# Layer-1 edge loop: the logit offset moves from the Vector engine to the Scalar engine, with `cosb` double-buffered

A Trainium2 kernel in raw Bass, reviewed for correctness before it was run.

## The reference

~~~python
import numpy as np
import jax
import jax.numpy as jnp
def _softmax(x, axis=-1):
    return jax.nn.softmax(x, axis=axis)
def _gelu(x):
    return jax.nn.gelu(x, approximate=True)
def _silu(x):
    return jax.nn.silu(x)
def _sigmoid(x):
    return jax.nn.sigmoid(x)
def _layernorm(x, axis=-1, eps=1e-05):
    m = jnp.mean(x, axis=axis, keepdims=True)
    v = jnp.var(x, axis=axis, keepdims=True)
    return (x - m) / jnp.sqrt(v + eps)
def _scatter_add(tgt, idx, src, axis=0):
    return tgt.at[idx].add(src)
def _segment_sum(src, seg, n):
    return jax.ops.segment_sum(src, seg, n)
kernel_name = 'mk_gnn_preln_d2_gnn_r16_19786e'
def setup_inputs(seed: int=0):
    np.random.seed(seed)
    _w = jnp.asarray
    def _rec_inputs():
        import jax
        import jax.numpy as jnp
        _gk = jax.random.key(seed)
        x = -0.0001978 + 0.9998 * jax.random.normal(jax.random.fold_in(_gk, 1), (6250, 128), jnp.float32)
        _s = jax.random.randint(jax.random.fold_in(_gk, 2), (100000,), 0, 6250, jnp.int32)
        _d = jax.random.randint(jax.random.fold_in(_gk, 3), (100000,), 0, 6250, jnp.int32)
        _loop = jnp.arange(6250, dtype=jnp.int32)
        src = jnp.concatenate([_s, _d, _loop])
        dst = jnp.concatenate([_d, _s, _loop])
        _o = jnp.argsort(dst, stable=True)
        src = src[_o]
        dst = dst[_o]
        return (x, src, dst)
    x, src, dst = _rec_inputs()
    def _L0_gnn_setup():
        import jax, jax.numpy as jnp
        import numpy as np
        N_NODES = 3125
        N_EDGES = 50000
        D_MODEL = 128
        N_HEAD = 8
        key = jax.random.key(seed)
        k_e, k_x, k_q, k_k, k_v = jax.random.split(key, 5)
        bound = float(np.sqrt(6.0 / (D_MODEL + D_MODEL)))
        return {'edge_index': jax.random.randint(k_e, (2, N_EDGES), 0, N_NODES, dtype=jnp.int64), 'embeds': jax.random.normal(k_x, (N_NODES, D_MODEL), dtype=jnp.float32), 'Wq': jax.random.uniform(k_q, (D_MODEL, D_MODEL), jnp.float32, -bound, bound), 'Wk': jax.random.uniform(k_k, (D_MODEL, D_MODEL), jnp.float32, -bound, bound), 'Wv': jax.random.uniform(k_v, (D_MODEL, D_MODEL), jnp.float32, -bound, bound), 'gamma': jnp.ones((D_MODEL,), jnp.float32), 'beta': jnp.zeros((D_MODEL,), jnp.float32), 'n_head': N_HEAD}
    _L0_gnn_all = _L0_gnn_setup()
    _L0_gnn_in = {k: v for k, v in _L0_gnn_all.items() if k in ('Wq', 'Wk', 'Wv', 'gamma', 'beta')}
    del _L0_gnn_all
    def _L1_gnn_setup():
        import jax, jax.numpy as jnp
        import numpy as np
        N_NODES = 2500
        N_EDGES = 40000
        D_FEAT = 128
        key = jax.random.key(seed)
        k1, k2, k3, k4 = jax.random.split(key, 4)
        x = jax.random.normal(k1, (N_NODES, D_FEAT), dtype=jnp.float32)
        beta = jax.random.uniform(k2, (1,), dtype=jnp.float32)
        row = jax.random.randint(k3, (N_EDGES,), 0, N_NODES)
        col = (row + 1 + jax.random.randint(k4, (N_EDGES,), 0, N_NODES - 1)) % N_NODES
        edge_index = jnp.stack([row, col]).astype(jnp.int64)
        return {'x': x, 'beta': beta, 'edge_index': edge_index}
    _L1_gnn_all = _L1_gnn_setup()
    _L1_gnn_in = {k: v for k, v in _L1_gnn_all.items() if k in ('beta',)}
    del _L1_gnn_all
    return {'x': x, 'src': src, 'dst': dst, 'L0_gnn_Wq': _L0_gnn_in['Wq'], 'L0_gnn_Wk': _L0_gnn_in['Wk'], 'L0_gnn_Wv': _L0_gnn_in['Wv'], 'L0_gnn_gamma': _L0_gnn_in['gamma'], 'L0_gnn_beta': _L0_gnn_in['beta'], 'L1_gnn_beta': _L1_gnn_in['beta']}
def reference(x, src, dst, L0_gnn_Wq, L0_gnn_Wk, L0_gnn_Wv, L0_gnn_gamma, L0_gnn_beta, L1_gnn_beta):
    import jax
    import jax.numpy as jnp
    def _L0_gnn_ref(edge_index, embeds, Wq, Wk, Wv, gamma, beta, n_head):
        import jax, jax.numpy as jnp
        import numpy as np
        N_NODES = 3125
        N_EDGES = 50000
        D_MODEL = 128
        N_HEAD = 8
        rows, cols = (edge_index[0], edge_index[1])
        nvar, d_model = embeds.shape
        evar = rows.shape[0]
        hd = d_model // n_head
        rowE = embeds[rows]
        colE = embeds[cols]
        qE = (rowE @ Wq).reshape(evar, n_head, hd)
        kE = (colE @ Wk).reshape(evar, n_head, hd)
        vE = (colE @ Wv).reshape(evar, n_head, hd)
        att = jnp.einsum('ehd,ehd->eh', qE, kE)
        att = jnp.clip(att, -10.0, 10.0)
        expAtt = jnp.exp(att)
        attNorm = jax.ops.segment_sum(expAtt, rows, num_segments=nvar)[rows]
        att = expAtt / (attNorm + 1e-08)
        resE = (att[..., None] * vE).reshape(evar, d_model)
        res = jax.ops.segment_sum(resE, rows, num_segments=nvar)
        res = res + embeds
        mean = jnp.mean(res, axis=-1, keepdims=True)
        var = jnp.mean(jnp.square(res - mean), axis=-1, keepdims=True)
        res = (res - mean) * jax.lax.rsqrt(var + 1e-06) * gamma + beta
        return res
    def _L1_gnn_ref(x, beta, edge_index):
        import jax, jax.numpy as jnp
        import numpy as np
        N_NODES = 2500
        N_EDGES = 40000
        D_FEAT = 128
        num_nodes = x.shape[0]
        row, col = (edge_index[0], edge_index[1])
        loop = jnp.arange(num_nodes, dtype=row.dtype)
        row = jnp.concatenate([row, loop])
        col = jnp.concatenate([col, loop])
        norm = jnp.linalg.norm(x, axis=1)
        alpha = jnp.sum(x[row] * x[col], axis=1) / (norm[row] * norm[col])
        alpha = alpha * beta[0]
        amax = jax.ops.segment_max(alpha, row, num_segments=num_nodes)
        alpha = jnp.exp(alpha - amax[row])
        denom = jax.ops.segment_sum(alpha, row, num_segments=num_nodes)
        alpha = alpha / denom[row]
        out = jax.ops.segment_sum(alpha[:, None] * x[col], row, num_segments=num_nodes)
        return out
    edge_index = jnp.stack([src, dst])
    h = jnp.maximum(_layernorm(x, axis=-1), 0.0)
    x = x + _L0_gnn_ref(edge_index, h, L0_gnn_Wq, L0_gnn_Wk, L0_gnn_Wv, L0_gnn_gamma, L0_gnn_beta, 8)
    h = jnp.maximum(_layernorm(x, axis=-1), 0.0)
    x = x + _L1_gnn_ref(h, L1_gnn_beta, edge_index)
    return x
_drawn_inputs = setup_inputs
def setup_inputs(seed=0):
    import zlib
    import numpy as np
    out = dict(_drawn_inputs(seed))
    spreads = {'L0_gnn_gamma': (1.0, 0.2), 'L0_gnn_beta': (0.0, 0.1)}
    factors = {}
    for name, (base, spread) in spreads.items():
        noise = np.random.default_rng([zlib.crc32(name.encode()), seed]).standard_normal(out[name].shape)
        drawn = base * np.exp(spread * noise) if base else spread * noise
        out[name] = jnp.asarray(drawn.astype(out[name].dtype))
    for name, factor in factors.items():
        out[name] = (out[name] * factor).astype(out[name].dtype)
    return out
~~~

## The kernel before

This version passed the check below.

Parts that the change does not touch are left out, as marked.

~~~python
import concourse.bass as bass
from concourse import mybir
from contextlib import ExitStack
P = 128
N = 6250
D = 128
HEADS = 8
HD = D // HEADS
E = 206250
NBLK = (N + P - 1) // P
NPAD = NBLK * P
NBUK = NBLK + 1
TAIL = N - (NBLK - 1) * P
LASTB = NBLK - 1
STEP = 10
CHUNK = 90
SPC = CHUNK // STEP
PLACED_AT, FLIP_AT, SIGN_AT, START_AT, STAGE_AT, ROWS_AT, ADDR_AT, HOT_AT, ROWI_AT = 3, 6, 1, 4, 8, 8, 8, 1, 13
CROW = CHUNK * NBUK // 9
NCHUNK = 18
COLS = NCHUNK * CHUNK
LASTROW = E - (P - 1) * COLS
PAD_SRC = P * NBLK
BATCH = 5
BATCHES = CHUNK // BATCH
BRING = 6
GT = 4
GE = GT * P
ROW = GT
CG = (P * CHUNK + NBUK * (ROW - 1) + ROW * P - 1) // (ROW * P)
ALL_ROWS = (E + NCHUNK * NBLK * (ROW - 1)) // ROW
GROUPS = (ALL_ROWS + NBLK * (P - 1)) // P
ROOM = GROUPS + NCHUNK * CG
NT = GT * GROUPS
PACK = 256
# ... lines 36 to 39 left out
TW = D + 2
QKV_TILES = 4
# ... lines 42 to 44 left out
ALU = mybir.AluOpType
ACT = mybir.ActivationFunctionType
AX_X = mybir.AxisListType.X
# ... lines 48 to 63 left out
def sort_and_project(nc, mem, dram, ins):
    src, dst, x, wq, wk, wv, gamma, beta, cos_beta = ins
    with ExitStack() as ctx:
        def sb(name, shape, dt=f32):
            return ctx.enter_context(nc.sbuf_tensor(name, shape, dt))
        def sem(name):
            return ctx.enter_context(nc.semaphore(name))
        iota, ident, x_sb, q_sb = mem["iota"], mem["ident"], mem["x"], mem["q"]
        h_sb = mem["h"][:, 0:NBLK * D].rearrange("p (t f) -> p t f", f=D)
        slots, loc_f, blkid, gb_sb, cb_sb = mem["slots"], mem["loc"], mem["blkid"], mem["gb"], mem["cb"]
        PS = mem["psum"]
        ends = sb("ends", [P, 2 * COLS], i32)
# ... lines 76 to 489 left out
        def _(dve):
# ... lines 491 to 516 left out
            dve.wait_ge(s_dst, 32)
            link(ts(pk_f[:, :], dst_i[:, :], float(PACK), 1.0, ALU.mult, ALU.add))
            tt(pk_f[:, :], pk_f[:, :], scratch, ALU.add).then_inc(s_packed, 1)
            dve.wait_ge(s_packed, 1)
            B = slice(0, NBUK)
            by_chunk = "p (k c) -> p k c"
            dve.wait_ge(s_cntb, 16)
            link(nc.vector.reduce_sum(rows[B, :], cnt[B, :].rearrange(by_chunk, c=CHUNK), AX_X))
            link(ts(n_i[B, 0, :], rows[B, :], float(ROW - 1), None, ALU.add))
            link(ts(n_i[B, 1, :], n_i[B, 0, :], ROW.bit_length() - 1, None, lsr))
            nc.vector.tensor_copy(rows[B, :], n_i[B, 1, :]).then_inc(s_gcount, 1)
            dve.wait_ge(s_gcount, 1)
            link(nc.vector.reduce_sum(bk[B, 0:1], rows[B, :], AX_X))
            link(ts(bk_i[B, 0:1], bk[B, 0:1], float(P - 1), None, ALU.add))
            link(ts(bk_i[B, 1:2], bk_i[B, 0:1], 7, None, lsr))
            nc.vector.tensor_copy(bk[B, 1:2], bk_i[B, 1:2]).then_inc(s_gcount, 1)
            link(nc.vector.memset(off[B, :], 0.0))
            link(nc.vector.tensor_tensor_scan(off[B, :], cnt[B, :], off[B, :], 0.0, ALU.add, ALU.add))
            link(tt(off[B, :], off[B, :], cnt[B, :], ALU.subtract))
            link(nc.vector.memset(delta[B, :], 0.0))
            link(nc.vector.tensor_tensor_scan(before[B, :], rows[B, :], delta[B, :], 0.0, ALU.add, ALU.add))
            link(tt(before[B, :], before[B, :], rows[B, :], ALU.subtract))
            dve.wait_ge(s_base, 1)
            link(nc.vector.tensor_copy(bk[B, 2:3], base_ps))
            link(nc.vector.tensor_copy(first[B, :], first_ps))
            ts(edge[B, :], first[B, :], -1.0, 0.5, ALU.mult, ALU.add).then_inc(s_edge, 1)
            off_k = off[B, :].rearrange(by_chunk, c=CHUNK)
            link(stt(step_d[B, :].unsqueeze(2), first[B, :].unsqueeze(2), float(ROW), off_k[:, :, 0:1],
                     ALU.mult, ALU.subtract))
            tt(off_k, off_k, over(step_d[B, :], CHUNK), ALU.add).then_inc(s_off, 1)
            link(ts(bk[B, 3:4], bk[B, 2:3], float(P), None, ALU.mult))
            link(stt(delta[B, :], before[B, :], bk[B, 3:4], first[B, :], ALU.add, ALU.subtract))
            stt(delta[B, :], delta[B, :], keep[B, :], room[B, :], ALU.mult, ALU.add).then_inc(s_delta, 1)
            ts(ge[0:NBLK, :], iota_g[0:NBLK, :], bk[0:NBLK, 2:3], None, ALU.is_ge).then_inc(s_ge, 1)
            dve.wait_ge(s_offT, 1)
# ... lines 552 to 572 left out
            dve.wait_ge(s_gid, 1)
            link(ts(gid[:, :], gid_ps, -1.0, None, ALU.add))
            link(nc.vector.tensor_copy(blkid[:, :], gid[:, :]))
            def hot_of(t, r):
# ... lines 577 to 579 left out
            def pick(t, r, m):
# ... lines 581 to 585 left out
                tt(ranked[:, k, :].rearrange("p (b c) -> p b c", c=STEP),
                   rank_ps[k].rearrange("p (b c) -> p b c", c=STEP),
                   hot[:, r, :, m * STEP:(m + 1) * STEP], ALU.mult).then_inc(s_ranked, 1)
            def total(t, r, m):
                k, q = (SPC * r + m) % 2, SPC * (2 * t + r) + m
# ... lines 591 to 597 left out
            def split(t, r):
# ... lines 599 to 608 left out
                nc.vector.tensor_copy(part_f[:, r, :], pos_r[:, :]).then_inc(s_split, 1)
                tt(place_f[:, r, :], pos_g[:, :], pos_s[:, :], ALU.add).then_inc(s_split, 1)
            def addresses(t, r):
                ch = 2 * t + r
                dve.wait_ge(s_rowsread, ch + 1)
                tt(row_i[:, 0, :], row_f[:, :], rho[:, :], ALU.add).then_inc(s_rowi, 1)
                dve.wait_ge(s_rowi, 3 * ch + 1)
                ts(row_i[:, 1, :], row_i[:, 0, :], P - 1, None, ALU.bitwise_and).then_inc(s_rowi, 1)
# ... lines 617 to 619 left out
                stt(addr[:, r, :], row_i[:, 1, :], float(ROOM), row_i[:, 2, :],
                    ALU.mult, ALU.add).then_inc(s_addr, 1)
            def chunk(t, r):
                ch, following, next_but_one = 2 * t + r, after(t, r, 1), after(t, r, 2)
# ... lines 624 to 655 left out
            link(nc.vector.reduce_sum(stat[:, 0, :], x_sb[:, :, :], AX_X))
            link(nc.vector.tensor_scalar(stat[:, 0, :], stat[:, 0, :], 1.0 / D, None, ALU.mult))
            nc.vector.tensor_tensor(h_sb[:, :, :], x_sb[:, :, :], over(stat[:, 0, :], D), ALU.subtract).then_inc(s_xc, 1)
            dve.wait_ge(s_sq, 1)
            link(nc.vector.reduce_sum(stat[:, 1, :], q_sb[:, :, :], AX_X))
            nc.vector.tensor_scalar(stat[:, 1, :], stat[:, 1, :], 1.0 / D, 1e-5, ALU.mult, ALU.add).then_inc(s_var, 1)
            dve.wait_ge(s_std, 1)
            link(nc.vector.reciprocal(stat[:, 3, :], stat[:, 2, :]))
            link(nc.vector.tensor_tensor(h_sb[:, :, :], h_sb[:, :, :], over(stat[:, 3, :], D), ALU.mult))
            nc.vector.tensor_scalar(h_sb[:, :, :], h_sb[:, :, :], 0.0, None, ALU.max).then_inc(s_h, 1)
            for b in range(NBLK):
# ... lines 667 to 669 left out
            link(nc.vector.tensor_scalar(loc_f[:, :].bitcast(i32), slots[:, :], PACK - 1, None, ALU.bitwise_and))
            link(nc.vector.tensor_scalar(loc_f[:, :], loc_f[:, :].bitcast(i32), -1.0, None, ALU.add))
            link(nc.vector.tensor_scalar(slots[:, :], slots[:, :], PACK.bit_length() - 1, None,
                                         ALU.logical_shift_right))
# ... lines 674 to 699 left out
def layer0_edges(nc, mem, dram):
    with ExitStack() as ctx:
        def sb(name, shape, dt=f32):
            return ctx.enter_context(nc.sbuf_tensor(name, shape, dt))
        def sem(name):
            return ctx.enter_context(nc.semaphore(name))
# ... lines 706 to 708 left out
        PS = mem["psum"]
        G = sb("kv_rows", [P, RING0, GT, 2 * D])
# ... lines 711 to 727 left out
        s_q = sem("s_q0")
        s_prod = sem("s_prod0")
        s_red = sem("s_red0")
        s_clip = sem("s_clip0")
# ... lines 732 to 758 left out
            walk(act, step, RING0, drain=0)
        @block.tensor
        def _(pe):
            def step(i, u, t):
                if inside(i + 1):
                    blk = block_of(pe, blkid, i + 1)
                    pe.wait_ge(s_hotT, i + 2)
                    need(pe, s_prod, i)
                    for j in range(GT):
                        last = nc.tensor.matmul(Q_ps[(u + 1) % 2][:, j * P:(j + 1) * P],
                                                hotT[:, (u + 1) % 2, j * P:(j + 1) * P],
                                                q_sb[:, ds(blk, 1), :].rearrange("p o f -> p (o f)"),
                                                start=True, stop=True)
                    last.then_inc(s_q, 1)
                if inside(i + 2):
                    pe.wait_ge(s_hot, i + 3)
                    need(pe, s_hotT, i + 1)
                    for j in range(GT):
                        last = nc.tensor.transpose(T_ps[u % 2][:, j * P:(j + 1) * P],
                                                   hot[:, (u + 2) % RING0, j * P:(j + 1) * P], ident[:, :])
                    last.then_inc(s_T, 1)
                if inside(i - 1):
                    pe.wait_ge(s_vx, i)
                    need(pe, s_acc, i - 2)
                    for j in range(GT):
                        last = nc.tensor.matmul(S_ps[(u + 1) % 2], hot[:, (u - 1) % RING0, j * P:(j + 1) * P],
                                                vx[:, (u + 1) % 2, j, :], start=(j == 0), stop=(j == GT - 1))
                    last.then_inc(s_sum, 1)
            walk(pe, step, RING0, drain=1)
        @block.vector
        def _(dve):
            nc.vector.memset(acc[:, :], 0.0).then_inc(s_zero, 1)
            dve.wait_ge(s_zero, 1)
            def step(i, u, t):
                if inside(i + 2):
                    need(dve, s_sum, i + 3 - RING0)
                    nc.vector.tensor_tensor(hot[:, (u + 2) % RING0, :].rearrange("p (j n) -> p j n", n=P),
                                            over(loc_f[:, ds(GT * (i + 2), GT)], P), under(iota[:, :], GT),
                                            ALU.is_equal).then_inc(s_hot, 1)
                if inside(i):
                    dve.wait_ge(s_gat[u], 16 * GT * (t + 1))
                    dve.wait_ge(s_q, i + 1)
                    need(dve, s_red, i)
                    nc.vector.tensor_tensor(prod[:, :].rearrange("p (j f) -> p j f", f=D),
                                            Q_ps[u % 2].rearrange("p (j f) -> p j f", f=D),
                                            G[:, u, :, 0:D], ALU.mult).then_inc(s_prod, 1)
                if inside(i - 2):
                    blk = block_of(dve, blkid, i - 2)
                    dve.wait_ge(s_sum, i - 1)
                    need(dve, s_acc, i - 2)
                    rows = acc[:, ds(blk * AW0, AW0)]
                    nc.vector.tensor_tensor(rows, rows, S_ps[u % 2], ALU.add).then_inc(s_acc, 1)
                if inside(i):
                    dve.wait_ge(s_prod, i + 1)
                    nc.vector.reduce_sum(att[:, u % 2, :],
                                         prod[:, :].rearrange("p (a d) -> p a d", d=HD), AX_X).then_inc(s_red, 1)
                if inside(i - 1):
                    dve.wait_ge(s_ex, i)
                    need(dve, s_sum, i - 2)
                    v = vx[:, (u + 1) % 2, :, :]
                    nc.vector.tensor_tensor(v[:, :, 0:D].rearrange("p j (h d) -> p j h d", d=HD),
                                            G[:, (u - 1) % RING0, :, D:2 * D].rearrange("p j (h d) -> p j h d", d=HD),
                                            v[:, :, D:AW0].unsqueeze(3).broadcast_to((P, GT, HEADS, HD)),
                                            ALU.mult).then_inc(s_vx, 1)
                if inside(i):
                    dve.wait_ge(s_red, i + 1)
                    need(dve, s_ex, i - 1)
                    nc.vector.tensor_scalar(clip[:, u % 2, :], att[:, u % 2, :], -10.0, 10.0,
                                            ALU.max, ALU.min).then_inc(s_clip, 1)
            walk(dve, step, RING0, drain=2)
def between_layers(nc, mem, dram):
    with ExitStack() as ctx:
        def sb(name, shape, dt=f32):
            return ctx.enter_context(nc.sbuf_tensor(name, shape, dt))
        def sem(name):
            return ctx.enter_context(nc.semaphore(name))
        x_sb, q_sb, gb, cb = mem["x"], mem["q"], mem["gb"], mem["cb"]
        h_sb = mem["h"][:, 0:NBLK * D].rearrange("p (t f) -> p t f", f=D)
        acc = mem["acc"][:, 0:NBLK * AW0].rearrange("p (t f) -> p t f", f=AW0)
        table = mem["acc"][:, 0:NBLK * TW].rearrange("p (t f) -> p t f", f=TW)
        sums = mem["h"][:, :].rearrange("p (t f) -> p t f", f=AW1)
        rden = sb("rden", [P, NBLK, HEADS])
        mean = sb("mean", [P, NBLK])
        var = sb("var", [P, NBLK])
        std = sb("std", [P, NBLK])
        rstd = sb("rstd", [P, NBLK])
        s_v = sem("s_v1")
        s_centred = sem("s_centred")
        s_sq = sem("s_sq1")
        s_var = sem("s_var1")
        s_std = sem("s_std1")
        s_tab = sem("s_tab")
        s_h1 = sem("s_h1")
        block = ctx.enter_context(nc.Block())
        @block.sync
        def _(sp):
            sp.wait_ge(s_tab, 1)
            sp.dma_start(dram["h1"].rearrange("(t p) f -> p t f", p=P), table[:, :, :]).then_inc(s_h1, 16)
            sp.wait_ge(s_h1, 16)
        @block.scalar
        def _(act):
            for n, (centred, square) in enumerate(((q_sb, h_sb), (h_sb, q_sb), (table[:, :, 0:D], q_sb))):
                act.wait_ge(s_centred, n + 1)
                nc.scalar.activation(square[:, :, :], centred[:, :, :], ACT.Square).then_inc(s_sq, 1)
                act.wait_ge(s_var, n + 1)
                nc.scalar.activation(std[:, :], var[:, :], ACT.Sqrt).then_inc(s_std, 1)
        @block.vector
        def _(dve):
            link = Chain(dve, s_v)
            tt, ts = nc.vector.tensor_tensor, nc.vector.tensor_scalar
            def normalise(src, centred, squares, n, eps):
                link(nc.vector.reduce_sum(mean[:, :], src, AX_X))
                link(ts(mean[:, :], mean[:, :], 1.0 / D, None, ALU.mult))
                tt(centred[:, :, :], src, over(mean[:, :], D), ALU.subtract).then_inc(s_centred, 1)
                dve.wait_ge(s_sq, n)
                link(nc.vector.reduce_sum(var[:, :], squares[:, :, :], AX_X))
                ts(var[:, :], var[:, :], 1.0 / D, eps, ALU.mult, ALU.add).then_inc(s_var, 1)
                dve.wait_ge(s_std, n)
                link(nc.vector.reciprocal(rstd[:, :], std[:, :]))
            link(ts(rden[:, :, :], acc[:, :, D:AW0], 1e-8, None, ALU.add))
            link(nc.vector.reciprocal(rden[:, :, :], rden[:, :, :]))
            heads = "p t (h d) -> p t h d"
            link(tt(q_sb[:, :, :].rearrange(heads, d=HD), acc[:, :, 0:D].rearrange(heads, d=HD),
                    rden[:, :, :].unsqueeze(3).broadcast_to((P, NBLK, HEADS, HD)), ALU.mult))
            link(tt(q_sb[:, :, :], q_sb[:, :, :], h_sb[:, :, :], ALU.add))
            normalise(q_sb[:, :, :], q_sb, h_sb, 1, 1e-6)
            link(tt(q_sb[:, :, :], q_sb[:, :, :], over(rstd[:, :], D), ALU.mult))
            link(tt(q_sb[:, :, :], q_sb[:, :, :], under(gb[:, 0, :], NBLK), ALU.mult))
            link(tt(q_sb[:, :, :], q_sb[:, :, :], under(gb[:, 1, :], NBLK), ALU.add))
            link(tt(x_sb[:, :, :], x_sb[:, :, :], q_sb[:, :, :], ALU.add))
            normalise(x_sb[:, :, :], h_sb, q_sb, 2, 1e-5)
            link(tt(h_sb[:, :, :], h_sb[:, :, :], over(rstd[:, :], D), ALU.mult))
            nc.vector.memset(table[:, :, D:D + 1], 1.0)
            ts(table[:, :, 0:D], h_sb[:, :, :], 0.0, None, ALU.max).then_inc(s_centred, 1)
            dve.wait_ge(s_sq, 3)
            nc.vector.reduce_sum(var[:, :], q_sb[:, :, :], AX_X).then_inc(s_var, 1)
            dve.wait_ge(s_std, 3)
            link(ts(std[:, :], std[:, :], 1e-30, None, ALU.max))
            link(nc.vector.reciprocal(rstd[:, :], std[:, :]))
            nc.vector.tensor_copy(table[:, :, D + 1:TW], rstd[:, :].unsqueeze(2)).then_inc(s_tab, 1)
            link(ts(mean[:, :], rstd[:, :], cb[:, 0:1], None, ALU.mult))
            link(tt(q_sb[:, :, :], table[:, :, 0:D], over(mean[:, :], D), ALU.mult))
            link(ts(cb[:, 1:2], cb[:, 0:1], -1.0, None, ALU.mult))
            link(tt(cb[:, 2:3], cb[:, 0:1], cb[:, 1:2], ALU.max))
            link(ts(cb[:, 1:2], cb[:, 2:3], 1.01, 1e-3, ALU.mult, ALU.add))
            link(nc.vector.tensor_copy(sums[:, :, :], table[:, :, 0:AW1]))
            link(tt(var[:, :], var[:, :], rstd[:, :], ALU.mult))
            link(tt(var[:, :], var[:, :], mean[:, :], ALU.mult))
            link(ts(mem["top"][:, :], var[:, :], cb[:, 1:2], None, ALU.add))
def layer1_edges(nc, mem, dram):
    with ExitStack() as ctx:
        def sb(name, shape, dt=f32):
            return ctx.enter_context(nc.sbuf_tensor(name, shape, dt))
        def sem(name):
            return ctx.enter_context(nc.semaphore(name))
        iota, ident, q_sb = mem["iota"], mem["ident"], mem["q"]
        slots, loc_f, blkid, cb = mem["slots"], mem["loc"], mem["blkid"], mem["cb"]
        acc = mem["h"]
        PS = mem["psum"]
        G = sb("h_rows", [P, RING1, GT, TW])
        idx = sb("idx_ring1", [P, RING1, GT], i32)
        hot = sb("hot1", [P, RING1, GE])
        hotT = sb("hotT1", [P, RING1, GE])
        prod = sb("prod1", [P, GE])
        cosb = sb("cosb", [P, GT])
        logit = sb("logit", [P, RING1, GT])
        hotl = sb("hotl", [P, 2, GE])
        hotw = sb("hotw", [P, 2, GE])
        gmax = sb("gmax", [P, 1])
        top = mem["top"]
        newtop = sb("newtop", [P, RING1])
        fall = sb("fall", [P, 2])
        corr = sb("corr", [P, RING1])
        below = sb("below", [P, 2, GT])
        wgt = sb("wgt", [P, 2, GT])
        T_ps = [PS[:, 512 * k:512 * k + GE] for k in (0, 1)]
        Q_ps = [PS[:, 512 * k:512 * k + GE] for k in (2, 3)]
        S_ps = [PS[:, 512 * k:512 * k + AW1] for k in (4, 5)]
        L_ps = PS[:, 512 * 6:512 * 6 + GE]
        E_ps = PS[:, 512 * 7:512 * 7 + GT]
        s_idx = sem("s_idx1")
        s_gat = [sem(f"s_gat1_{k}") for k in range(RING1)]
        s_go = sem("s_go1")
        s_hot = sem("s_hot1")
        s_T = sem("s_T1")
        s_hotT = sem("s_hotT1")
        s_q = sem("s_q1")
        s_prod = sem("s_prod1")
        s_logit = sem("s_logit")
        s_hotl = sem("s_hotl")
        s_L = sem("s_L")
        s_gmax = sem("s_gmax")
        s_newtop = sem("s_newtop")
        s_fall = sem("s_fall")
        s_top = sem("s_top")
        s_corr = sem("s_corr")
        s_E = sem("s_E")
        s_below = sem("s_below")
        s_wgt = sem("s_wgt")
        s_hotw = sem("s_hotw")
        s_sum = sem("s_sum1")
        s_acc = sem("s_acc1")
        block = ctx.enter_context(nc.Block())
        @block.gpsimd
        def _(pool):
            gather_groups(pool, RING1, dram["h1"], G, idx, s_idx, s_sum, s_gat, s_go)
        @block.scalar
        def _(act):
            def indices(g, u):
                if inside(g):
                    nc.scalar.copy(idx[:, u, :], slots[:, ds(GT * g, GT)]).then_inc(s_idx, 1)
            for g in range(RING1):
                indices(g, g)
            def scaled(out, u, scale):
                for j in range(GT):
                    last = nc.scalar.activation(out[:, j * P:(j + 1) * P], hot[:, u, j * P:(j + 1) * P],
                                                ACT.Copy, scale=scale[:, j:j + 1])
                return last
            def step(i, u, t):
                if inside(i - 1):
                    act.wait_ge(s_logit, i)
                    need(act, s_L, i - 2)
                    scaled(hotl[:, (u + 1) % 2, :], (u - 1) % RING1, logit[:, (u - 1) % RING1, :]).then_inc(s_hotl, 1)
                if inside(i + 2):
                    act.wait_ge(s_T, i + 3)
                    need(act, s_E, i + 3 - RING1)
                    nc.scalar.activation(hotT[:, (u + 2) % RING1, :], T_ps[u % 2], ACT.Copy).then_inc(s_hotT, 1)
                if inside(i - 2):
                    act.wait_ge(s_fall, i - 1)
                    need(act, s_acc, i - 1 - RING1)
                    w = (u - 2) % RING1
                    nc.scalar.activation(corr[:, w:w + 1], fall[:, u % 2:u % 2 + 1], ACT.Exp).then_inc(s_corr, 1)
                if inside(i - 3):
                    p = (u + 1) % 2
                    act.wait_ge(s_below, i - 2)
                    nc.scalar.activation(wgt[:, p, :], below[:, p, :], ACT.Exp).then_inc(s_wgt, 1)
                if inside(i):
                    act.wait_ge(s_prod, i + 1)
                    indices(i + RING1, u)
                if inside(i - 3):
                    act.wait_ge(s_wgt, i - 2)
                    need(act, s_sum, i - 4)
                    scaled(hotw[:, p, :], (u - 3) % RING1, wgt[:, p, :]).then_inc(s_hotw, 1)
            walk(act, step, RING1, drain=3, peel=2)
        @block.tensor
        def _(pe):
            def step(i, u, t):
                if inside(i + 1):
                    blk = block_of(pe, blkid, i + 1)
                    pe.wait_ge(s_hotT, i + 2)
                    need(pe, s_prod, i)
                    for j in range(GT):
                        last = nc.tensor.matmul(Q_ps[(u + 1) % 2][:, j * P:(j + 1) * P],
                                                hotT[:, (u + 1) % RING1, j * P:(j + 1) * P],
                                                q_sb[:, ds(blk, 1), :].rearrange("p o f -> p (o f)"),
                                                start=True, stop=True)
                    last.then_inc(s_q, 1)
                if inside(i - 1):
                    pe.wait_ge(s_hotl, i)
                    need(pe, s_gmax, i - 1)
                    for j in range(GT):
                        last = nc.tensor.transpose(L_ps[:, j * P:(j + 1) * P],
                                                   hotl[:, (u + 1) % 2, j * P:(j + 1) * P], ident[:, :])
                    last.then_inc(s_L, 1)
                if inside(i + 2):
                    pe.wait_ge(s_hot, i + 3)
                    need(pe, s_hotT, i + 1)
                    for j in range(GT):
                        last = nc.tensor.transpose(T_ps[u % 2][:, j * P:(j + 1) * P],
                                                   hot[:, (u + 2) % RING1, j * P:(j + 1) * P], ident[:, :])
                    last.then_inc(s_T, 1)
                if inside(i - 2):
                    pe.wait_ge(s_newtop, i - 1)
                    need(pe, s_below, i - 2)
                    for j in range(GT):
                        last = nc.tensor.matmul(E_ps[:, j:j + 1], hotT[:, (u - 2) % RING1, j * P:(j + 1) * P],
                                                newtop[:, (u - 2) % RING1:(u - 2) % RING1 + 1],
                                                start=True, stop=True)
                    last.then_inc(s_E, 1)
                if inside(i - 4):
                    pe.wait_ge(s_hotw, i - 3)
                    need(pe, s_acc, i - 5)
                    for j in range(GT):
                        last = nc.tensor.matmul(S_ps[u % 2], hotw[:, u % 2, j * P:(j + 1) * P],
                                                G[:, (u - 4) % RING1, j, 0:AW1],
                                                start=(j == 0), stop=(j == GT - 1))
                    last.then_inc(s_sum, 1)
            walk(pe, step, RING1, drain=4)
        @block.vector
        def _(dve):
            def step(i, u, t):
                if inside(i - 2):
                    blk = block_of(dve, blkid, i - 2)
                    w = (u - 2) % RING1
                    v = u % 2
                    old, new = top[:, ds(blk, 1)], newtop[:, w:w + 1]
                if inside(i + 2):
                    need(dve, s_hotw, i + 3 - RING1)
                    need(dve, s_T, i + 3 - RING1)
                    nc.vector.tensor_tensor(hot[:, (u + 2) % RING1, :].rearrange("p (j n) -> p j n", n=P),
                                            over(loc_f[:, ds(GT * (i + 2), GT)], P), under(iota[:, :], GT),
                                            ALU.is_equal).then_inc(s_hot, 1)
                if inside(i - 2):
                    dve.wait_ge(s_L, i - 1)
                    nc.vector.reduce_max(gmax[:, :], L_ps, AX_X).then_inc(s_gmax, 1)
                if inside(i):
                    dve.wait_ge(s_gat[u], 16 * GT * (t + 1))
                    dve.wait_ge(s_q, i + 1)
                    need(dve, s_logit, i)
                    for j in range(GT):
                        last = nc.vector.scalar_tensor_tensor(prod[:, j * P:(j + 1) * P], Q_ps[u % 2][:, j * P:(j + 1) * P],
                                                              G[:, u, j, D + 1:TW], G[:, u, j, 0:D], ALU.mult,
                                                              ALU.mult, accum_out=cosb[:, j:j + 1])
                    last.then_inc(s_prod, 1)
                if inside(i - 2):
                    dve.wait_ge(s_gmax, i - 1)
                    need(dve, s_top, i - 2)
                    need(dve, s_E, i - 1 - RING1)
                    nc.vector.tensor_tensor(new, old, gmax[:, :], ALU.max).then_inc(s_newtop, 1)
                if inside(i - 2):
                    dve.wait_ge(s_newtop, i - 1)
                    need(dve, s_corr, i - 3)
                    nc.vector.tensor_tensor(fall[:, v:v + 1], old, new, ALU.subtract).then_inc(s_fall, 1)
                if inside(i - 3):
                    dve.wait_ge(s_E, i - 2)
                    need(dve, s_wgt, i - 4)
                    nc.vector.tensor_tensor(below[:, (u + 1) % 2, :], logit[:, (u - 3) % RING1, :], E_ps,
                                            ALU.subtract).then_inc(s_below, 1)
                if inside(i - 2):
                    dve.wait_ge(s_fall, i - 1)
                    nc.vector.tensor_tensor(old, old, new, ALU.max).then_inc(s_top, 1)
                if inside(i - 5):
                    blk5 = block_of(dve, blkid, i - 5)
                    dve.wait_ge(s_sum, i - 4)
                    dve.wait_ge(s_corr, i - 4)
                    need(dve, s_acc, i - 5)
                    rows = acc[:, ds(blk5 * AW1, AW1)]
                    w5 = (u - 5) % RING1
                    nc.vector.scalar_tensor_tensor(rows, rows, corr[:, w5:w5 + 1], S_ps[(u + 1) % 2],
                                                   ALU.mult, ALU.add).then_inc(s_acc, 1)
                if inside(i):
                    dve.wait_ge(s_prod, i + 1)
                    need(dve, s_hotl, i + 1 - RING1)
                    nc.vector.tensor_scalar(logit[:, u, :], cosb[:, :], cb[:, 1:2], None,
                                            ALU.add).then_inc(s_logit, 1)
            walk(dve, step, RING1, drain=5, peel=2)
def finish(nc, mem, out):
    with ExitStack() as ctx:
        den = ctx.enter_context(nc.sbuf_tensor("den", [P, NBLK], f32))
        s_v = ctx.enter_context(nc.semaphore("s_v2"))
        s_res = ctx.enter_context(nc.semaphore("s_res"))
        s_out = ctx.enter_context(nc.semaphore("s_out"))
        x_sb, q_sb = mem["x"], mem["q"]
        acc = mem["h"][:, :].rearrange("p (t f) -> p t f", f=AW1)
        half = LASTB // 2
        block = ctx.enter_context(nc.Block())
        @block.vector
        def _(dve):
            link = Chain(dve, s_v)
            sums = acc[:, :, D:AW1].rearrange("p t o -> p (t o)")
            link(nc.vector.reciprocal(den[:, :], sums))
            for a, b in ((0, half), (half, NBLK)):
                link(nc.vector.tensor_tensor(q_sb[:, a:b, :], acc[:, a:b, 0:D], over(den[:, a:b], D), ALU.mult))
                nc.vector.tensor_tensor(q_sb[:, a:b, :], q_sb[:, a:b, :], x_sb[:, a:b, :], ALU.add).then_inc(s_res, 1)
        @block.sync
        def _(sp):
            sp.wait_ge(s_res, 1)
            sp.dma_start(out[0:half * P, :].rearrange("(t p) f -> p t f", p=P), q_sb[:, 0:half, :]).then_inc(s_out, 16)
            sp.wait_ge(s_res, 2)
            sp.dma_start(out[half * P:LASTB * P, :].rearrange("(t p) f -> p t f", p=P),
                         q_sb[:, half:LASTB, :]).then_inc(s_out, 16)
            sp.dma_start(out[LASTB * P:N, :], q_sb[0:TAIL, LASTB, :]).then_inc(s_out, 16)
            sp.wait_ge(s_out, 48)
_INS = ["x", "src", "dst", "L0_gnn_Wq", "L0_gnn_Wk", "L0_gnn_Wv", "L0_gnn_gamma", "L0_gnn_beta", "L1_gnn_beta"]
def program(nc, x, src, dst, wq, wk, wv, gamma, beta, cos_beta, out):
    dram = {
        "sorted": nc.dram_tensor("sorted_edges", (P * ROOM, ROW), i32).ap(),
        "counts": nc.dram_tensor("column_counts", (NCHUNK, NBUK * CHUNK), f32).ap(),
        "offs": nc.dram_tensor("column_offsets", (2, COLS, NBUK), bf16).ap(),
        "kv": nc.dram_tensor("kv_table", (NPAD, 2 * D), f32).ap(),
        "h1": nc.dram_tensor("h1_table", (NPAD, TW), f32).ap(),
    }
    with ExitStack() as ctx:
        def sb(name, shape, dt=f32):
            return ctx.enter_context(nc.sbuf_tensor(name, shape, dt))
        mem = {
            "iota": sb("iota", [P, P]),
            "ident": sb("ident", [P, P]),
            "x": sb("x_sb", [P, NBLK, D]),
            "h": sb("h_sb", [P, NBLK * AW1]),
            "q": sb("q_sb", [P, NBLK, D]),
            "slots": sb("slots", [P, NT], i32),
            "loc": sb("loc_f", [P, NT]),
            "blkid": sb("blkid", [1, GROUPS], i32),
            "acc": sb("acc", [P, max(NBLK * AW0, 2 * CHUNK * NBUK)]),
            "gb": sb("gb_sb", [P, 2, D]),
            "cb": sb("cb_sb", [P, 3]),
            "top": sb("top", [P, NBLK]),
            "psum": ctx.enter_context(nc.psum_tensor("psum", [P, 4096], f32)),
        }
        sort_and_project(nc, mem, dram, (src, dst, x, wq, wk, wv, gamma, beta, cos_beta))
        layer0_edges(nc, mem, dram)
        between_layers(nc, mem, dram)
        layer1_edges(nc, mem, dram)
        finish(nc, mem, out)
def kernel(**inputs):
    import numpy as np
    import concourse.bacc as bacc
    from concourse.bass_utils import run_bass_kernel_spmd
    nc = bacc.Bacc("TRN2", target_bir_lowering=False, num_devices=1)
    arrays, args = {}, []
    for name in _INS:
        a = np.ascontiguousarray(inputs[name])
        arrays[f"in_{name}"] = a
        args.append(nc.dram_tensor(f"in_{name}", a.shape, mybir.dt.from_np(a.dtype), kind="ExternalInput").ap())
    args.append(nc.dram_tensor("out_0", (N, D), f32, kind="ExternalOutput").ap())
    program(nc, *args)
    return run_bass_kernel_spmd(nc, [arrays], core_ids=[0]).results[0]["out_0"]
~~~

## The change

The change shortens the Vector engine's work per group in `layer1_edges`. The step that adds the bound `cb[:, 1:2]` to the cosine sums becomes a Scalar-engine `Identity` activation with a per-partition bias. `cosb` gets two halves, chosen by `u % 2`, so the Vector engine can start the next group's dot products before the previous logits are written. The waits on `s_logit`, `s_below` and `s_hotl` are adapted to the new producer.

~~~diff
--- before.py
+++ after.py
@@ -919,9 +919,9 @@
         idx = sb("idx_ring1", [P, RING1, GT], i32)
         hot = sb("hot1", [P, RING1, GE])
         hotT = sb("hotT1", [P, RING1, GE])
         prod = sb("prod1", [P, GE])
-        cosb = sb("cosb", [P, GT])
+        cosb = sb("cosb", [P, 2, GT])
         logit = sb("logit", [P, RING1, GT])
         hotl = sb("hotl", [P, 2, GE])
         hotw = sb("hotw", [P, 2, GE])
         gmax = sb("gmax", [P, 1])
@@ -993,8 +993,12 @@
                     act.wait_ge(s_below, i - 2)
                     nc.scalar.activation(wgt[:, p, :], below[:, p, :], ACT.Exp).then_inc(s_wgt, 1)
                 if inside(i):
                     act.wait_ge(s_prod, i + 1)
+                    need(act, s_below, i + 1 - RING1)
+                    need(act, s_hotl, i + 1 - RING1)
+                    nc.scalar.activation(logit[:, u, :], cosb[:, u % 2, :], ACT.Identity,
+                                         bias=cb[:, 1:2]).then_inc(s_logit, 1)
                     indices(i + RING1, u)
                 if inside(i - 3):
                     act.wait_ge(s_wgt, i - 2)
                     need(act, s_sum, i - 4)
@@ -1063,13 +1067,13 @@
                     nc.vector.reduce_max(gmax[:, :], L_ps, AX_X).then_inc(s_gmax, 1)
                 if inside(i):
                     dve.wait_ge(s_gat[u], 16 * GT * (t + 1))
                     dve.wait_ge(s_q, i + 1)
-                    need(dve, s_logit, i)
+                    need(dve, s_logit, i - 1)
                     for j in range(GT):
                         last = nc.vector.scalar_tensor_tensor(prod[:, j * P:(j + 1) * P], Q_ps[u % 2][:, j * P:(j + 1) * P],
                                                               G[:, u, j, D + 1:TW], G[:, u, j, 0:D], ALU.mult,
-                                                              ALU.mult, accum_out=cosb[:, j:j + 1])
+                                                              ALU.mult, accum_out=cosb[:, u % 2, j:j + 1])
                     last.then_inc(s_prod, 1)
                 if inside(i - 2):
                     dve.wait_ge(s_gmax, i - 1)
                     need(dve, s_top, i - 2)
@@ -1095,13 +1099,8 @@
                     rows = acc[:, ds(blk5 * AW1, AW1)]
                     w5 = (u - 5) % RING1
                     nc.vector.scalar_tensor_tensor(rows, rows, corr[:, w5:w5 + 1], S_ps[(u + 1) % 2],
                                                    ALU.mult, ALU.add).then_inc(s_acc, 1)
-                if inside(i):
-                    dve.wait_ge(s_prod, i + 1)
-                    need(dve, s_hotl, i + 1 - RING1)
-                    nc.vector.tensor_scalar(logit[:, u, :], cosb[:, :], cb[:, 1:2], None,
-                                            ALU.add).then_inc(s_logit, 1)
             walk(dve, step, RING1, drain=5, peel=2)
 def finish(nc, mem, out):
     with ExitStack() as ctx:
         den = ctx.enter_context(nc.sbuf_tensor("den", [P, NBLK], f32))
~~~

## The check

The check is the build for the chip, then a run in the instruction-level simulator with its race detector on. The run must end, and the outputs must be finite and agree with the reference within bounds. The ways it can end:

A. it passes
B. a data race: two accesses to the same memory (SBUF, PSUM or DRAM) that nothing orders, a PSUM bank conflict among them
C. a semaphore race: a wait that different increments can meet, or an increment or clear that is not ordered with a wait and can change what the wait sees
D. deadlock or hang: instructions wait on each other for ever, whether the build finds the cycle, the simulator stops, or the run times out
E. NaN or inf turns up in an output or on the way
F. wrong values: finite, but they differ from the reference by more than the check allows
G. a read of memory that was never written or still holds another tile's data, or an access out of bounds
H. the build refuses the kernel: no space, an operand or instruction that the hardware rules do not allow, or a check of the builder such as low-precision accumulation
I. the chip stops the program with an error

## The review, before the run

`RING1`, `walk` and `need` are not shown. The existing parity indexing (`Q_ps[u % 2]`) requires an even `RING1`. `need` is taken to skip counts of zero or less.

**`cosb`.** DVE writes half `u % 2` for group i, and ACT reads it after `act.wait_ge(s_prod, i + 1)`. DVE writes that half again at i+2 under `need(dve, s_logit, i - 1)`, which at step i means groups up to i-2 are done. This is exact for two halves. The four accumulating instructions share one increment on the last, as `Q_ps` reuse already does.

**`logit`.** ACT now writes it.
- `hotl` reads it on ACT after `act.wait_ge(s_logit, i)`.
- `below` reads it on DVE. That read is ordered through s_logit, s_hotl, s_L, s_gmax, s_newtop and s_E, also in the drain steps.
- Slot reuse needs group i-RING1 finished by both readers. `need(act, s_below, i + 1 - RING1)` and `need(act, s_hotl, i + 1 - RING1)` say that.

**Counts.** `s_logit` still rises once per group, now from ACT alone. No wait has two producers.

**Deadlock.**
- ACT step i issues hotl(i-1), hotT(i+2), corr(i-2), wgt(i-3), logit(i), hotw(i-3).
- Of the logits, DVE prod(i) needs only logit(i-2), from ACT step i-2.
- L(i-2), which DVE needs at step i, comes from PE step i-1. It depends on hotl(i-2), the first act of ACT step i-1.
- No cycle appears.

**Operands and numerics.** The `Identity` input is [P, GT], the bias is [P, 1] fp32, and `cb` was written in an earlier block. The sum is the same fp32 addition. `cosb` grows by 16 bytes per partition.

**`prod`, the least trusted place.** It is still one buffer, `prod = sb("prod1", [P, GE])`. DVE overwrites all of it for every group and nobody reads it.

Before, the tail of step i held `dve.wait_ge(s_prod, i + 1)`, and the next group had `need(dve, s_logit, i)`. Each write therefore had to finish before the next began. Both are gone or relaxed: `need(dve, s_logit, i - 1)` implies only prod(i-2).

In steady state another self-wait closes the gap. After prod(i), DVE issues newtop(i-2) and then `dve.wait_ge(s_newtop, i - 1)`. With in-order completion that covers prod(i). But this sits under `inside(i - 2)`, so steps 0 and 1 lack it:
- Step 0: hot(2), then prod(0).
- Step 1: hot(3), then prod(1). It waits for `s_gat[1]`, `s_q >= 2` and `need(s_logit, 0)`, which waits for nothing. Q(1) on PE carries `need(pe, s_prod, 0)`, also empty. Nothing shown orders prod(0) before prod(1).
- Step 2: prod(2) waits for `s_q >= 3` and `s_logit >= 1`. Both lead back to prod(0), and so does `s_L >= 1`. prod(1) and prod(2) are unordered too.

These are write-after-write pairs on one engine, so the verdict depends on whether the detector counts program order as enough. The Trainium skill's VectorE page says its per-instruction drain is no data-visibility fence, though its measurements concern reads after writes.

The code argues that the rule is strict. It self-waits even for same-engine write-after-read: `dve.wait_ge(s_fall, i - 1)` before the `top` update, `need(dve, s_red, i)` before layer 0's `prod`, and the old `need(dve, s_logit, i)`. No overlapping same-engine write without a wait is visible on the Vector engine in the passing version. If the detector exempts such pairs, the rest holds and the values are right.

Chances: A 0.34, B 0.57, C 0.02, D 0.03, E 0.005, F 0.01, G 0.005, H 0.015, I 0.005.

Forecast: B

## The result

The version failed with a data race.

~~~text
RaceCondition: Single-core race (core 0)
WRITE(prod1) without proper synchronization with prior op WRITE(prod1) which is DVE instruction #4097, but this WRITE is only synchronized with DVE instructions through #4095.
Prior Instruction I-8527 : DVE TensorScalarPtr wait:S[s_q1]>=1 out=[dt.float32@prod1_set:[[512, 128], [1, 128]], dt.float32@cosb_set:[[8, 128], [1, 1]]] in=[dt.float32@psum_set+1024:[[4096, 128], [1, 128]], dt.float32@h_rows_set+129:[[4160, 128], [1, 1]], dt.float32@h_rows_set:[[4160, 128], [1, 128]]] op0=AluOpType.mult reverse0=False op1=AluOpType.mult reverse1=False apply_transpose=False is_tensor_scalar_addr=False is_scalar_tensor_tensor=True is_tensor_tensor_scan=False negate_second_output=False 
Current Instruction I-8534 : DVE TensorScalarPtr wait:S[s_q1]>=2 out=[dt.float32@prod1_set:[[512, 128], [1, 128]], dt.float32@cosb_set+4:[[8, 128], [1, 1]]] in=[dt.float32@psum_set+1536:[[4096, 128], [1, 128]], dt.float32@h_rows_set+649:[[4160, 128], [1, 1]], dt.float32@h_rows_set+520:[[4160, 128], [1, 128]]] op0=AluOpType.mult reverse0=False op1=AluOpType.mult reverse1=False apply_transpose=False is_tensor_scalar_addr=False is_scalar_tensor_tensor=True is_tensor_tensor_scan=False negate_second_output=False 
~~~

## The repair

A later version passed the same check. Against the failing version:

~~~diff
--- before.py
+++ after.py
@@ -1063,18 +1063,19 @@
                                             over(loc_f[:, ds(GT * (i + 2), GT)], P), under(iota[:, :], GT),
                                             ALU.is_equal).then_inc(s_hot, 1)
                 if inside(i - 2):
                     dve.wait_ge(s_L, i - 1)
                     nc.vector.reduce_max(gmax[:, :], L_ps, AX_X).then_inc(s_gmax, 1)
                 if inside(i):
                     dve.wait_ge(s_gat[u], 16 * GT * (t + 1))
                     dve.wait_ge(s_q, i + 1)
                     need(dve, s_logit, i - 1)
+                    need(dve, s_prod, i)
                     for j in range(GT):
                         last = nc.vector.scalar_tensor_tensor(prod[:, j * P:(j + 1) * P], Q_ps[u % 2][:, j * P:(j + 1) * P],
                                                               G[:, u, j, D + 1:TW], G[:, u, j, 0:D], ALU.mult,
                                                               ALU.mult, accum_out=cosb[:, u % 2, j:j + 1])
                     last.then_inc(s_prod, 1)
                 if inside(i - 2):
                     dve.wait_ge(s_gmax, i - 1)
                     need(dve, s_top, i - 2)
                     need(dve, s_E, i - 1 - RING1)
~~~

## Why

`prod` is a single buffer, `prod = sb("prod1", [P, GE])`. The four `scalar_tensor_tensor` instructions of every group overwrite all of it. In `layer1_edges` nothing reads it; only the accumulator outputs in `cosb` are used.

Before the change, two lines ordered one group's writes before the next group's. The tail of the Vector step held `dve.wait_ge(s_prod, i + 1)`, and the next group's products waited under `need(dve, s_logit, i)`, when the Vector engine itself produced `s_logit`. The change moved the logit instruction away together with its wait, and relaxed the second wait to `need(dve, s_logit, i - 1)`. The relaxed count is exact for `cosb`, which now has two halves. `prod` kept one copy.

The message fits groups 0 and 1:
- The prior write waits `S[s_q1]>=1`, reads `psum_set+1024` (`Q_ps[0]`), and writes `prod1_set` at offset 0 and `cosb_set` at offset 0. That is i = 0, j = 0.
- The current write waits `S[s_q1]>=2`, reads `psum_set+1536` (`Q_ps[1]`), and writes the same `prod1_set` bytes and `cosb_set+4`. That is i = 1, j = 0.
- The `h_rows` row is 4160 elements and one ring slot is GT × TW = 4 × 130 = 520, so `RING1` is 8 and `h_rows_set+520` is slot 1.

At i = 1 the waits before `prod` are `s_gat[1]`, `s_q` at 2 and `need(dve, s_logit, 0)`. With i = 0 for PE, Q(1) was issued under `need(pe, s_prod, 0)`. Zero counts ask for nothing. Q(1) also needs `s_hotT` at 2, which on the Vector engine leads back to nothing later than `hot` of group 1.

If the Vector instructions in front are `hot` of group 1, `hot` of group 2, then the first product of group 0, they would be #4095, #4096 and #4097. That agrees with "only synchronized with DVE instructions through #4095". The body of `walk` is not printed, so this numbering is an inference.

From step 2 on, a later wait hides the omission. After prod(i) the Vector engine issues the `newtop` instruction and then `dve.wait_ge(s_newtop, i - 1)`. In-order completion makes that cover prod(i). Both lines sit under `inside(i - 2)`, so steps 0 and 1 lack them. By the same count prod(2) waits on nothing later than prod(0), so the pair of groups 1 and 2 is open too. The run stopped at the first pair and does not show it.

The whole repair is `need(dve, s_prod, i)`. At i = 1 it waits for `s_prod` at 1, which the last product of group 0 raises; at i = 2 it waits for 2, which closes the second pair. It is a real order between the writes, not a way around the check. No value depended on that order, because the overwritten bytes have no reader. For later groups the `s_newtop` wait already implies it. The `need(dve, s_logit, i - 1)` line beside it stays for `cosb`.

A second copy of `prod`, chosen by `u % 2`, should also do if SBUF has the room: `need(dve, s_logit, i - 1)` then covers the write two groups back (not run).

The runs show that the detector does not take program order on the Vector engine as enough for two overlapping writes. This does not extend to every engine: the four accumulating matmuls into one `S_ps` bank on PE have no wait between them, and that code passed. They do not show whether the two writes would ever really land out of order.

## On a chip

By the code the fault would not change the result on a chip: `prod` has no reader in `layer1_edges`, and the two groups' accumulator outputs go to different halves of `cosb`. The Trainium skill's VectorE page reports stale reads between consecutive unsynchronised Vector instructions but measures no pair of writes, so whether these would land out of order is not shown.

## The review in hindsight

The review named the buffer, the trips and the letter. The deciding step was to ask what remained to order `prod` once one old wait was gone and the other relaxed. It found the `s_newtop` wait that covers the steady state, then noticed "But this sits under `inside(i - 2)`, so steps 0 and 1 lack it". It then resolved each wait at i = 1 to a count, including PE's `need(pe, s_prod, 0)`, and found nothing leading back to prod(0). The message reports that pair.

Its open question was whether the detector lets program order excuse a same-engine overwrite. It answered from the passing code, which waits on itself even for same-engine write-after-read. The failure confirms that reading for two writes on the Vector engine.

## What to carry to other kernels

When a wait is removed or relaxed because one buffer was doubled, list every buffer that the old wait protected, including outputs that nobody reads; for each, check which remaining wait orders its next write. Here the detector reported two overlapping writes by the Vector engine that no semaphore ordered. Resolve the remaining waits to numbers for the first few trips, because a wait under `inside(i - 2)` can cover the steady state while the opening steps have nothing.
